# A change to a kernel

A Trainium2 kernel in raw Bass. Each change is traced through the code before it is run; then its result is given, and at the end why.

## The inputs

From the reference program:

~~~python
kernel_name = 'mk_xattn_ffn_d1_seqx_r4_061e3f'
~~~

The reference program's inputs, by name, type and shape:

~~~text
x: float32 [16, 100, 512]
ctx_2048: float32 [16, 361, 512]
itok_BxS_0_1023: int32 [16, 100]
L0_xattn_W_kvc: float32 [512, 128]
L0_xattn_W_dq: float32 [512, 192]
L0_xattn_W_uq: float32 [192, 2048]
L0_xattn_W_qr: float32 [192, 1024]
L0_xattn_W_uk: float32 [128, 2048]
L0_xattn_W_kr: float32 [128, 64]
L0_xattn_W_uv: float32 [128, 2048]
L0_xattn_W_o: float32 [2048, 512]
L0_ffn_gate_w: float32 [1408, 512]
L0_ffn_up_w: float32 [1408, 512]
L0_ffn_down_w: float32 [512, 1408]
L0_ffn_gate_s: float32 [1408]
L0_ffn_up_s: float32 [1408]
L0_ffn_down_s: float32 [512]
~~~

## The kernel

This version passes the check below. Parts that the changes do not touch are left out, as marked.

~~~python
from contextlib import ExitStack
import numpy as np
import concourse.bass as bass
from concourse import mybir
F32 = mybir.dt.float32
F32R = mybir.dt.float32r
I32 = mybir.dt.int32
BF16 = mybir.dt.bfloat16
ALU = mybir.AluOpType
ACT = mybir.ActivationFunctionType
AX = mybir.AxisListType
P = 128
NB, LQ, LK, D = 16, 100, 361, 512
H, HD, R = 16, 128, 64
KVC, QC = 128, 192
LOOKBACK = 8
WIN = LOOKBACK + 1
# ... lines 18 to 21 left out
KC = D // P
TOK = NB * LQ
GQ = 7
GK = GQ * WIN
HALF = P // 2
GR = P
GROUPS = 3
GSTART = (0, 13, 26)
STEP = 40
STEPS = 8
TB = STEP * STEPS
BLOCKS = TOK // TB
BG = STEPS * GROUPS
ALLG = BLOCKS * BG
PERIOD = 5
HH = H // 2
SR = GQ * HH
SK = 2 * SR
LT = 80
NLT = TB // LT
ROW = KVC + R
KT = 3
# ... lines 44 to 55 stand in the diff
    def __call__(self, b, k):
        return b * self.per + k
def build(nc, a):
    with ExitStack() as whole:
        def sb(name, shape, dt=F32, stack=whole):
# ... lines 61 to 67 stand in the diff
        rows = sb("rows", [LT, NLT, D])
        with ExitStack() as plain:
            rowsT32 = sb("rowsT32", [P, KC, TB], F32, plain)
# ... lines 71 to 73 left out
        ln_q = NormStage("lnq", sb, sem, rows, rowsT32, None, ps, ident)
        ln_f = NormStage("lnf", sb, sem, rows, rowsT, four, ps, ident)
# ... lines 76 to 80 left out
        qc_mm = sem("qc_mm")
        ffn = {}
        with ExitStack() as places:
# ... lines 84 to 91 left out
                ffn["raw"] = sb("ffn_raw", [P, IC, WR], F32, plain)
            ffn["lo"] = sb("ffn_lo", [P, IC, WR], F32R, places)
            ffn["hi_front"] = sb("hi_front", [P, FRONT, WR], F32R, places)
            ffn["unread"] = sb("unread", [P, WR], F32, places)
        w = {}
        for name, shape, dt in (
            ("wvo_hi", [P, H, D], F32R), ("wvo_lo", [P, H, D], F32R),
            ("wl_hi", [P, H, P], F32R), ("wl_lo", [P, H, P], F32R), ("wl_2", [P, H, P], F32R),
            ("wr_hi", [P, H, R], F32R), ("wr_lo", [P, H, R], F32R), ("wr_2", [P, H, R], F32R),
# ... lines 101 to 107 stand in the diff
        build_setup(nc, a, w, ps, ident, table, rows, rowsT32, four32, ln_q, qc_mm)
        with ExitStack() as ctx:
            with nc.Block() as block:
                shared = build_attention(nc, block, ctx, a, w, ffn, ps, ident, table, x1, rows, rowsT32, four,
                                         ln_q, ln_f, sums, qc_mm)
                build_ffn(nc, block, ctx, a, ffn, ps, ident, x1, rows, rowsT, four, ln_f, sums, scale, shared,
                          low_mass, low_any, low_flag)
def compress(pe, b, m, w, rowsT, ps, ln, qc_mm):
    pe.wait_ge(ln.hi_ok, Count(NLT)(b, NLT))
    for c in range(KC):
        last = pe.matmul(ps[:, m, 0:TB], w["wdq"][:, c, m * P:(m + 1) * P], rowsT[:, c, :],
                         start=(c == 0), stop=(c == KC - 1))
    last.then_inc(qc_mm, 1)
def build_setup(nc, a, w, ps, ident, table, rows, rowsT, four, ln, qc_mm):
    with ExitStack() as ctx:
        def sb(name, shape, dt=F32, stack=ctx):
            return stack.enter_context(nc.sbuf_tensor(name, shape, dt))
        def sem(name):
            return ctx.enter_context(nc.semaphore(name))
        RAWS = 4
        UQ, UK, UV, QR, WO = 0, 2 * P, 3 * P, 4 * P, 5 * P
        HW = WO + D
        with ExitStack() as plain:
            raw = [sb(f"ctx_raw{i}", [P, KC, TROWS], F32, plain) for i in range(RAWS)]
        lo = [sb(f"ctx_lo{i}", [P, KC, TROWS], F32R) for i in range(RAWS)]
# ... lines 133 to 145 stand in the diff
        part = [sb(f"tab_part{i}", [P, KT, ROW]) for i in range(2)]
        tab = [sb(f"tab{i}", [P, KT, ROW]) for i in range(2)]
        segh = sb("segh", [P, ALLG], I32)
# ... lines 149 to 155 stand in the diff
        sink = sb("sink", [P, KT, R])
        wkv_raw = four[:, :, 0:ROW]
        wkvcT = four[:, :, ROW:ROW + P]
        wkr = sb("wkr", [P, R])
        wkv = sb("wkv", [P, KC, 2 * ROW], F32R)
        hw = [sb(f"head_w{i}", [P, HW]) for i in range(2)]
        w_in, kr_in, seg_in, rk_in, const_in, mask_in = (
            sem(s) for s in ("w_in", "kr_in", "seg_in", "rk_in", "const_in", "mask_in"))
        ctx_in = [sem(f"ctx_in{i}") for i in range(RAWS)]
        hw_in = [sem(f"head_in{i}") for i in range(2)]
        fold, fold_ev, wkv_hi, wkv_lo = (sem(s) for s in ("fold", "fold_ev", "wkv_hi", "wkv_lo"))
        pad, sums, mean, ctx_hi, ctx_lo = (sem(s) for s in ("pad", "sums", "mean", "ctx_hi", "ctx_lo"))
        mm, part_ev, tab_sum, rope_c, rope_s, tab_done = (
            sem(s) for s in ("mm", "part_ev", "tab_sum", "rope_c", "rope_s", "tab_done"))
# ... lines 170 to 176 stand in the diff
                turn(n, 0, n)
            with eng.Fori(1, NB // 4) as q:
                for i in range(4):
                    turn(4 * q + i, q, i)
        with nc.Block() as block:
            @block.sync
            def _(sp):
                def load_ctx(n, i):
                    sp.dma_start(raw[i][:, :, 0:LK], a["ctxT"][bass.ds(n, 1), :, :, :].rearrange("o p c k -> (o p) c k")
                                 ).then_inc(ctx_in[i], 16)
                def load_head(n, i):
                    sp.dma_start(hw[i][:, :], a["head_w"][bass.ds(n, 1), :, :].rearrange("o p c -> (o p) c")
                                 ).then_inc(hw_in[i], 16)
                sp.dma_start(wkvcT, a["wkvcT"].rearrange("p (c k) -> p c k", c=KC)).then_inc(kr_in, 16)
# ... lines 191 to 197 stand in the diff
                load_ctx(1, 1)
                load_head(0, 0)
                sp.dma_start(rows[:, :, :], a["x"][0:TB, :].rearrange("(t p) d -> p t d", p=LT)).then_inc(x_in, 16)
# ... lines 201 to 213 left out
                    sp.wait_ge(r_lo, 2 * n - 2)
                    load_head(n, n % 2)
                sp.wait_ge(const_in, 80)
# ... lines 217 to 222 stand in the diff
                pool.dma_start(w["mask"][:, :], a["mask"]).then_inc(const_in, 16)
                pool.dma_start(w["cosq"][:, :, :], a["cosq"]).then_inc(const_in, 16)
# ... lines 225 to 231 stand in the diff
                    for hf in range(2):
                        pool.tensor_tensor(rc[:, :, 32 * hf:32 * hf + 32], t[:, :, KVC + 32 * hf:KVC + 32 * hf + 32],
                                           cosk[:, :, :], ALU.mult).then_inc(rope_c, 1)
                        pool.tensor_tensor(rs[:, :, 32 * hf:32 * hf + 32],
                                           t[:, :, KVC + 32 - 32 * hf:KVC + 64 - 32 * hf],
                                           sink[:, :, 32 * hf:32 * hf + 32], ALU.mult).then_inc(rope_s, 1)
                    pool.wait_ge(rope_c, 2 * n + 2)
                    pool.wait_ge(rope_s, 2 * n + 2)
                    pool.tensor_tensor(t[:, :, KVC:ROW], rc[:, :, :], rs[:, :, :], ALU.add).then_inc(tab_done, 1)
                    pool.wait_ge(tab_done, n + 1)
                    pool.dma_start(table_rows[bass.ds(n, 1), :, :, :].rearrange("o p t c -> (o p) t c"),
                                   t[:, :, :]).then_inc(tab_out[i % 2], 16)
                    if isinstance(n, int) and n == 0:
                        ln.root(pool, 0)
# ... lines 246 to 256 stand in the diff
                act.wait_ge(fold_ev, 1)
                act.wait_ge(w_in, 16)
                act.activation(wkv[:, :, 0:ROW], wkv_raw[:, :, :], ACT.Copy).then_inc(wkv_hi, 1)
                def high_context(n, q, i):
                    act.wait_ge(ctx_in[i], 16 * (q + 1))
                    if not isinstance(n, int) or n >= 2:
                        act.wait_ge(mm, n - 1)
                    for c in range(KC):
# ... lines 265 to 274 stand in the diff
                    act.activation(part[i % 2][:, :, :], ps[:, b:b + 3, ROW:2 * ROW], ACT.Copy).then_inc(part_ev, 1)
                    act.wait_ge(l_mm, n + 1)
                    for k, name in enumerate(("wl_hi", "wl_2")):
                        act.activation(w[name][:, bass.ds(n, 1), :].rearrange("p o c -> p (o c)"),
                                       ps[:, 6, k * P:(k + 1) * P], ACT.Copy).then_inc(l_hi, 1)
                    act.wait_ge(v_mm, n + 1)
                    act.activation(w["wvo_hi"][:, bass.ds(n, 1), :].rearrange("p o c -> p (o c)"), ps[:, 7, :],
                                   ACT.Copy).then_inc(v_hi, 1)
                    for k, name in enumerate(("wr_hi", "wr_2")):
                        act.activation(w[name][:, bass.ds(n, 1), :].rearrange("p o c -> p (o c)"),
                                       hw[i % 2][:, QR + k * R:QR + (k + 1) * R], ACT.Copy).then_inc(r_hi, 1)
# ... lines 286 to 292 stand in the diff
                turns(act, turn)
                high_weights(NB - 1, NB - 1)
                for t in range(NLT):
                    ln.high(act, 0, t, (0, 1))
            @block.vector
            def _(dve):
                done = [0]
                def link(ins):
                    done[0] += 1
                    ins.then_inc(chain, 1)
                    dve.wait_ge(chain, done[0])
                def key_mask_work():
                    neg = w["neg_all"][:, :].rearrange("p (g j) -> p g j", j=WIN)
                    link(dve.tensor_copy(seghf[:, :], segh[:, :]))
                    link(dve.tensor_tensor(keyh[:, :, :], seghf[:, :].unsqueeze(2).to_broadcast([P, ALLG, WIN]),
                                           joff9[:, :].unsqueeze(1).to_broadcast([P, ALLG, WIN]), ALU.add))
                    link(dve.tensor_scalar(neg, keyh[:, :, :], 0.0, float(LK - 1), ALU.max, ALU.min))
# ... lines 310 to 327 stand in the diff
                                         blocks32[:, :].unsqueeze(1).to_broadcast([P, GROUPS, GK])))
                    dve.memset(done_mark[:, :], 0.0).then_inc(index_ok, 1)
                dve.wait_ge(wkv_hi, 1)
                dve.tensor_tensor(wkv[:, :, ROW:2 * ROW], wkv_raw[:, :, :], wkv[:, :, 0:ROW].bitcast(F32),
                                  ALU.subtract).then_inc(wkv_lo, 1)
                def low_weights(n, q, i):
# ... lines 334 to 337 left out
                    dve.tensor_tensor(tab[i % 2][:, :, :], ps[:, b:b + 3, 0:ROW], part[i % 2][:, :, :],
                                      ALU.add).then_inc(tab_sum, 1)
                    def at(name, rows=slice(0, P)):
                        return w[name][rows, bass.ds(n, 1), :].rearrange("p o c -> p (o c)")
                    dve.wait_ge(l_hi, 2 * n + 2)
                    dve.tensor_tensor(at("wl_lo"), ps[:, 6, 0:P], at("wl_hi").bitcast(F32),
                                      ALU.subtract).then_inc(l_lo, 1)
                    low = slice(R, P)
                    dve.tensor_tensor(at("wl_2", low), ps[low, 6, P:2 * P], at("wl_2", low).bitcast(F32),
                                      ALU.subtract).then_inc(l_lo, 1)
                    dve.wait_ge(v_hi, n + 1)
                    dve.tensor_tensor(at("wvo_lo"), ps[:, 7, :], at("wvo_hi").bitcast(F32),
                                      ALU.subtract).then_inc(v_lo, 1)
                    dve.wait_ge(r_hi, 2 * n + 2)
                    dve.tensor_tensor(at("wr_lo"), hw[i % 2][:, QR:QR + R], at("wr_hi").bitcast(F32),
                                      ALU.subtract).then_inc(r_lo, 1)
                    dve.tensor_tensor(at("wr_2", low), hw[i % 2][low, QR + R:QR + 2 * R],
# ... lines 355 to 362 stand in the diff
                        index_work()
                    if isinstance(n, int):
                        for piece in ((0, 1, 2, 3), (4,), (5,), (6,))[n]:
                            ln.piece(dve, 0, piece, x_in)
# ... lines 367 to 370 left out
            def _(pe):
# ... lines 372 to 377 left out
                def turn(n, q, i):
                    later = not isinstance(n, int)
                    b = 3 * (i % 2)
                    pe.wait_ge(ctx_hi, n + 1)
# ... lines 382 to 390 left out
                    pe.wait_ge(ctx_lo, n + 1)
# ... lines 392 to 408 left out
                pe.wait_ge(tab_sum, NB - 1)
# ... lines 410 to 413 left out
class NormStage:
    def __init__(self, tag, sb, sem, rows, t_hi, t_lo, ps, ident):
        self.rows, self.t_hi, self.t_lo, self.ps, self.ident = rows, t_hi, t_lo, ps, ident
# ... lines 417 to 421 left out
        self.stats_ok, self.power_ok, self.aggr_ok, self.var_ok, self.rstd_ok, self.norm_ok, self.turned, \
            self.hi_ok, self.lo_ok = (
                sem(f"{tag}_{s}") for s in ("stats", "power", "aggr", "var", "rstd", "norm", "turned", "hi", "lo"))
        self.read = self.hi_ok if t_lo is None else self.lo_ok
# ... lines 426 to 428 left out
    def variance(self, dve, b):
# ... lines 430 to 434 left out
        dve.tensor_scalar(self.var[:, :], self.mv[:, :, 1], EPS, None, ALU.add).then_inc(self.var_ok, 1)
# ... lines 436 to 439 left out
    def normalise(self, dve, b, t):
        dve.wait_ge(self.rstd_ok, self.c1(b, 1))
        dve.tensor_scalar(self.rows[:, t, :], self.rows[:, t, :], self.mv[:, t, 0:1],
                          self.rstd[:, t:t + 1], ALU.subtract, ALU.mult).then_inc(self.norm_ok, 1)
# ... lines 444 to 453 left out
    def high(self, act, b, t, banks):
        act.wait_ge(self.turned, self.c4(b, t + 1))
        act.activation(self.t_hi[:, :, t * LT:(t + 1) * LT], self._bank(t, banks), ACT.Copy).then_inc(self.hi_ok, 1)
    def low(self, dve, b, t, banks):
        dve.wait_ge(self.hi_ok, self.c4(b, t + 1))
        cols = slice(t * LT, (t + 1) * LT)
        dve.tensor_tensor(self.t_lo[:, :, cols], self._bank(t, banks), self.t_hi[:, :, cols].bitcast(F32),
                          ALU.subtract).then_inc(self.lo_ok, 1)
    def piece(self, dve, b, n, x_in, loads=1):
        if n == 0:
            dve.wait_ge(x_in, 16 * loads)
# ... lines 465 to 478 left out
class Residual:
    def __init__(self, tag, sem, rows, src, dst):
        self.src, self.dst, self.rows = src, dst, rows
        self.loaded = [sem(f"{tag}_in{i}") for i in range(2)]
        self.summed = sem(f"{tag}_sum")
        self.stored = [sem(f"{tag}_out{i}") for i in range(2)]
    def _tile(self, ap, b, t):
        return ap[bass.ds(b * TB + t * LT, LT), :]
    def load(self, sp, b, t, fresh=False):
# ... lines 488 to 491 left out
    def store(self, sp, b, t):
        sp.wait_ge(self.summed, Count(NLT)(b, t + 1))
        sp.dma_start(self._tile(self.dst, b, t), self.rows[t % 2][:, :]).then_inc(self.stored[t % 2], 16)
    def start(self, sp, b, fresh=False):
# ... lines 496 to 504 left out
    def add(self, dve, b, t, done, bank):
        i = t % 2
        dve.wait_ge(self.loaded[i], b * 32 + 16 * (t // 2) + 16)
        dve.wait_ge(done, Count(NLT)(b, t + 1))
        dve.tensor_tensor(self.rows[i][:, :], bank, self.rows[i][:, :], ALU.add).then_inc(self.summed, 1)
    def finish(self, sp):
        for s in self.stored:
            sp.wait_ge(s, 32 * BLOCKS)
def build_attention(nc, block, ctx, a, w, ffn, ps, ident, table, x1, rows, rowsT, four, ln, ln_f, sums, qc_mm):
    def sb(name, shape, dt=F32, stack=ctx):
        return stack.enter_context(nc.sbuf_tensor(name, shape, dt))
    def sem(name):
        return ctx.enter_context(nc.semaphore(name))
    E = 2 * GROUPS
# ... lines 519 to 524 stand in the diff
    rot = [sb(f"rot{i}", [GR, GROUPS, 2, R]) for i in range(2)]
    rc = sb("rot_c", [GR, GROUPS, R])
    rs = sb("rot_s", [GR, GROUPS, R])
    q_lat = sb("q_lat", [P, 2, TB, HH])
    with ExitStack() as s1:
        pf = [sb(f"prob_wide{i}", [P, E, GK], stack=s1) for i in range(2)]
        pt = [sb(f"probT{i}", [P, GROUPS * SK], stack=s1) for i in range(2)]
    with ExitStack() as s2:
        oT = sb("oT", [P, KC, TB], stack=s2)
    with ExitStack() as s3:
# ... lines 535 to 542 stand in the diff
    sd = [sb(f"score_shift{i}", [P, E, WIN]) for i in range(2)]
    ex = [sb(f"score_exp{i}", [P, E, WIN]) for i in range(2)]
    tot = sb("exp_sum", [P, E])
    inv = sb("exp_inv", [P, E])
    pn = sb("prob", [P, E, WIN])
    res = Residual("res", sem, sums, a["x"], x1)
    x_in, ffn_x_in, tick = sem("x_in"), sem("x1_in"), sem("waited_tick")
    ffn_in = [sem(f"ffn_in{c}") for c in range(IC)]
    whi_ok, wlo_ok = sem("ffn_hi_ok"), sem("ffn_lo_ok")
# ... lines 552 to 557 stand in the diff
        sem(s) for s in ("t_mm", "t_ev", "s_mm", "s_red", "s_scl", "s_max", "s_sub", "s_exp",
                         "s_sum", "s_inv", "s_pn", "pf_ok"))
    p_mm, p_ev, av_mm, lat_ev = (sem(s) for s in ("p_mm", "p_ev", "av_mm", "lat_ev"))
    oh_ok, ol_ok, oh_mm, o_mm, oT_act, oT_dve, bt_mm = (
# ... lines 562 to 568 stand in the diff
    def key_bank(s):
        return 4 if s == 1 else 2
    def q_bank(o):
        return o % 4 if o < 20 else o - 16
    def q_dst(o):
        kind, h = q_out[o]
        return q_lat[:, h % 2, :, h // 2] if kind == "lat" else q_rope[:, :, h]
    def side_tokens(s, side):
# ... lines 577 to 579 left out
        at = side * (GQ - 1)
# ... lines 581 to 591 left out
    def split_high(act, c):
        act.wait_ge(ffn_in[c], 16)
        act.activation(ffn_high(ffn, c), ffn["raw"][:, c, :], ACT.Copy).then_inc(whi_ok, 1)
    def split_low(dve, c):
        dve.wait_ge(whi_ok, c + 1)
        dve.tensor_tensor(ffn["lo"][:, c, :], ffn["raw"][:, c, :], ffn_high(ffn, c).bitcast(F32),
                          ALU.subtract).then_inc(wlo_ok, 1)
    @block.sync
    def _(sp):
        def body(b, first, last):
            sp.wait_ge(ln.turned, c4(b, NLT))
            if not last:
                sp.dma_start(rows[:, :, :], a["x"][bass.ds((b + 1) * TB, TB), :]
                             .rearrange("(t p) d -> p t d", p=LT)).then_inc(x_in, 16)
            else:
                for s in res.stored:
                    sp.wait_ge(s, 32)
                sp.dma_start(rows[:, :, :], x1[0:TB, :].rearrange("(t p) d -> p t d", p=LT)
                             ).then_inc(ffn_x_in, 16)
# ... lines 611 to 633 stand in the diff
            kr = kvg[:, s, :, KVC:ROW]
            pool.wait_ge(gath[s], gathered(b))
            if s >= 2:
                pool.wait_ge(tr_mm, c8(b, s - 1))
            if s >= 1 or not first:
                pool.wait_ge(rot_ok, c8(b, s))
            pool.tensor_tensor(rc[:, :, :].rearrange("p g (h r) -> p g h r", h=2),
                              kr.rearrange("p g (h r) -> p g h r", h=2),
                              w["cosq"][:, bass.ds(ph, GROUPS), :].unsqueeze(2)
                              .to_broadcast([GR, GROUPS, 2, R // 2]), ALU.mult).then_inc(rot_cs, 1)
            for hf in range(2):
                pool.tensor_tensor(rs[:, :, 32 * hf:32 * hf + 32], kr[:, :, 32 - 32 * hf:64 - 32 * hf],
                                  w["sinq"][:, bass.ds(ph, GROUPS), 32 * hf:32 * hf + 32],
                                  ALU.mult).then_inc(rot_cs, 1)
            pool.wait_ge(rot_cs, c24(b, 3 * s + 3))
            pool.tensor_tensor(rot[s % 2][:, :, :, :], rc[:, :, :].unsqueeze(2).to_broadcast([GR, GROUPS, 2, R]),
                              rs[:, :, :].unsqueeze(2).to_broadcast([GR, GROUPS, 2, R]), ALU.add).then_inc(rot_ok, 1)
# ... lines 651 to 677 stand in the diff
        for c in range(IC):
            pool.dma_start(ffn["raw"][:, c, :], a["ffn_w"][c]).then_inc(ffn_in[c], 16)
    @block.tensor
    def _(pe):
        def query(b, o):
            kind, h = q_out[o]
# ... lines 684 to 695 left out
        def turn_keys(b, s):
            pe.wait_ge(rot_ok, c8(b, s + 1))
            if s >= 2:
                pe.wait_ge(t_ev, c8(b, 1 if s == 2 else s))
                pe.wait_ge(tr_ev, c8(b, 1 if s == 2 else s))
# ... lines 701 to 714 left out
        def mask_and_rope(b, s):
            pe.wait_ge(tr_ev, c8(b, s + 1))
# ... lines 717 to 727 left out
        def latent(b, s):
            pe.wait_ge(t_ev, c8(b, s + 1))
# ... lines 730 to 737 left out
        def turn_probs(b, s):
            pe.wait_ge(idx_ok, 1)
            pe.wait_ge(pf_ok, c8(b, s + 1))
            if s >= 1:
                pe.wait_ge(p_ev, c16(b, 2 * s))
            for g in range(GROUPS):
                for e in range(2):
                    for side in range(2):
                        lo = side * HALF
                        at = g * SK + e * SR
# ... lines 748 to 750 left out
        def values(b, s):
# ... lines 752 to 759 left out
            last.then_inc(av_mm, 1)
# ... lines 761 to 822 left out
    def _(act):
        def split_compressed(b):
            for m, dst in enumerate((qc_hi, q2_hi)):
                act.wait_ge(qc_mm, c2(b, m + 1))
                act.activation(dst[:, :], ps[:, m, 0:TB], ACT.Copy).then_inc(qc_hi_ok, 1)
        def take_rope_keys(b, s):
            act.wait_ge(tr_mm, c8(b, s + 1))
            if s >= 2:
                act.wait_ge(s_mm, c16(b, 2 * s - 2))
            act.activation(ktr[s % 2][:, :], ps[:, key_bank(s) + 1, 0:GROUPS * GR], ACT.Copy).then_inc(tr_ev, 1)
        def take_latent_keys(b, s):
            act.wait_ge(t_mm, c8(b, s + 1))
            act.activation(ktn[s % 2][:, :], ps[:, key_bank(s), 0:GROUPS * GR], ACT.Copy).then_inc(t_ev, 1)
        def exps(b, s):
            act.wait_ge(s_sub, c8(b, s + 1))
            act.activation(ex[s % 2][:, :, :], sd[s % 2][:, :, :], ACT.Exp).then_inc(s_exp, 1)
        def take_probs(b, s):
            act.wait_ge(p_mm, c8(b, s + 1))
            for side in range(2):
                act.activation(pt[s % 2][side * HALF:side * HALF + GK, :], ps[0:GK, 4 + side, 0:GROUPS * SK],
                               ACT.Copy).then_inc(p_ev, 1)
        def take_values(b, s):
            act.wait_ge(av_mm, c8(b, s + 1))
            for side in range(2):
                if side:
                    act.wait_ge(lat_ev, c16(b, 2 * s + 1))
                act.activation(
                    side_tokens(s, side), ps[:, 6 + side, 0:GROUPS * SK].rearrange("p (g e r) -> p g e r", g=GROUPS, e=2),
                    ACT.Copy).then_inc(lat_ev, 1)
        def high_latent(b, h):
# ... lines 853 to 855 left out
            act.activation(o_hi[h % 2][:, :], q_lat[:, h % 2, :, h // 2], ACT.Copy).then_inc(oh_ok, 1)
        def body(b, first, last):
            if first:
                split_compressed(b)
            for o in range(0, len(q_out), 2):
# ... lines 861 to 864 left out
                act.activation(q_dst(o), ps[:, q_bank(o), 0:TB], ACT.Copy).then_inc(q_act, 1)
# ... lines 866 to 900 left out
            for m in (0, 2):
                act.activation(oT[:, m, :], ps[:, 4 + m, 0:TB], ACT.Copy).then_inc(oT_act, 1)
        blocks_of(act, body)
    @block.vector
    def _(dve):
        def split_compressed(b):
            for m, (hi, lo) in enumerate(((qc_hi, qc_lo), (q2_hi, q2_lo))):
                dve.wait_ge(qc_hi_ok, c2(b, m + 1))
                dve.tensor_tensor(lo[:, :], ps[:, m, 0:TB], hi[:, :].bitcast(F32),
                                  ALU.subtract).then_inc(qc_lo_ok, 1)
        def window(b, s):
# ... lines 912 to 917 left out
            dve.scalar_tensor_tensor(
# ... lines 919 to 922 left out
                op0=ALU.mult, op1=ALU.add).then_inc(s_scl, 1)
            dve.wait_ge(s_scl, c8(b, s + 1))
            dve.tensor_reduce(mx[:, :], sa[:, :, :], AX.X, ALU.max).then_inc(s_max, 1)
            dve.wait_ge(s_max, c8(b, s + 1))
            dve.tensor_tensor(sd[s % 2][:, :, :], sa[:, :, :],
                              mx[:, :].unsqueeze(2).to_broadcast([P, E, WIN]),
                              ALU.subtract).then_inc(s_sub, 1)
        def probs(b, s):
            dve.wait_ge(s_exp, c8(b, s + 1))
            dve.tensor_reduce(tot[:, :], ex[s % 2][:, :, :], AX.X, ALU.add).then_inc(s_sum, 1)
            dve.wait_ge(s_sum, c8(b, s + 1))
            dve.reciprocal(inv[:, :], tot[:, :]).then_inc(s_inv, 1)
            dve.wait_ge(s_inv, c8(b, s + 1))
            dve.tensor_tensor(pn[:, :, :], ex[s % 2][:, :, :],
                              inv[:, :].unsqueeze(2).to_broadcast([P, E, WIN]),
                              ALU.mult).then_inc(s_pn, 1)
            dve.wait_ge(s_pn, c8(b, s + 1))
            if s >= 2:
                dve.wait_ge(p_mm, c8(b, s - 1))
            dve.tensor_tensor(
# ... lines 943 to 945 left out
                .to_broadcast([P, E, GQ, WIN]), ALU.mult).then_inc(pf_ok, 1)
        def low_latent(b, h):
# ... lines 948 to 950 left out
            dve.tensor_tensor(o_lo[h % 2][:, :], q_lat[:, h % 2, :, h // 2], o_hi[h % 2][:, :].bitcast(F32),
                              ALU.subtract).then_inc(ol_ok, 1)
# ... lines 953 to 993 left out
def build_ffn(nc, block, ctx, a, ffn, ps, ident, x1, rows, rowsT, four, ln, sums, scale, attention,
              low_mass, low_any, low_flag):
    def sem(name):
        return ctx.enter_context(nc.semaphore(name))
    w_lo, h_hi, h_lo, act_g, hf, oT = (ffn[s] for s in ("lo", "h_hi", "h_lo", "silu", "hidden", "yT"))
    xT_hi, xT_lo = rowsT, four
    attn_res, attn_turn_back, attn_add_back, x_in, split_high, split_low, wlo_ok = attention
    s_in, tail_in, tail_out = sem("scale_in"), sem("tail_in"), sem("tail_out")
    mass_ok, any_step, any_mm, flag_ok = (sem(s) for s in ("mass_ok", "any_step", "any_mm", "flag_ok"))
    res = Residual("fres", sem, sums, x1, a["out"])
    g_mm, u_mm, silu_ok, hf_ok, hh_ok, hl_ok, d_mm, d_act, d_dve, y_mm = (
        sem(s) for s in ("g_mm", "u_mm", "silu_ok", "hf_ok", "hh_ok", "hl_ok", "d_mm", "d_act", "d_dve", "y_mm"))
    cI, c4, c2 = Count(IC), Count(NLT), Count(2)
    @block.sync
    def _(sp):
        def body(b, first, last):
            if not last:
                sp.wait_ge(ln.turned, c4(b, NLT))
                sp.dma_start(rows[:, :, :], x1[bass.ds((b + 1) * TB, TB), :]
                             .rearrange("(t p) d -> p t d", p=LT)).then_inc(x_in, 16)
# ... lines 1014 to 1024 left out
        sp.wait_ge(ln.turned, NLT * BLOCKS)
# ... lines 1026 to 1029 left out
        for t in range(2, NLT):
            sp.wait_ge(res.summed, NLT * (BLOCKS - 1) + t + 1)
            sp.dma_start(tail[1][t * LT:(t + 1) * LT, :], rows[:, t, :]).then_inc(tail_out, 16)
        for s in res.stored:
            sp.wait_ge(s, 32 * (BLOCKS - 1) + 16)
# ... lines 1035 to 1043 left out
    def _(pe):
# ... lines 1045 to 1060 left out
        def body(b, first, last_block, some_low):
            pe.wait_ge(ln.lo_ok, c4(b, NLT))
            for c in range(IC):
# ... lines 1064 to 1080 left out
                for which, done in ((0, g_mm), (1, u_mm)):
                    product(which, "hi", xT_hi, KC - 1, start=False, stop=True).then_inc(done, 1)
# ... lines 1083 to 1087 left out
            for m in range(KC):
# ... lines 1089 to 1107 left out
                product("hi", h_hi, IC - 1, start=False, stop=True).then_inc(d_mm, 1)
# ... lines 1109 to 1121 left out
    def _(act):
# ... lines 1123 to 1130 left out
        def high(b, c):
            act.wait_ge(hf_ok, cI(b, c + 1))
            act.activation(h_hi[:, c, :], hf[:, c % 2, :], ACT.Copy).then_inc(hh_ok, 1)
# ... lines 1134 to 1165 left out
    def _(dve):
# ... lines 1167 to 1171 left out
        def low(b, c):
            dve.wait_ge(hh_ok, cI(b, c + 1))
            dve.tensor_tensor(h_lo[:, c, :], hf[:, c % 2, :], h_hi[:, c, :].bitcast(F32),
                              ALU.subtract).then_inc(hl_ok, 1)
        def add_back(b, t):
            res.add(dve, b, t, y_mm, ps[0:LT, 6 + t % 2, :])
        def body(b, first, last):
            for c in range(IC):
# ... lines 1180 to 1183 left out
                dve.scalar_tensor_tensor(out=hf[:, c % 2, :], in0=ps[:, 2 + c % 2, 0:TB],
                                         scalar=scale[:, IC + c:IC + c + 1], in1=act_g[:, c % 2, :],
                                         op0=ALU.mult, op1=ALU.mult).then_inc(hf_ok, 1)
# ... lines 1187 to 1199 left out
            for m in range(KC):
# ... lines 1201 to 1204 left out
                if m % 2:
                    dve.wait_ge(d_mm, c4(b, m + 1))
                    dve.tensor_scalar(oT[:, m, :], ps[:, 4 + m % 2, 0:TB],
                                      scale[:, 2 * IC + m:2 * IC + m + 1], None, ALU.mult).then_inc(d_dve, 1)
# ... lines 1209 to 1211 left out
            if last:
# ... lines 1213 to 1215 left out
                for t in range(2, NLT):
                    dve.wait_ge(y_mm, c4(b, t + 1))
                    dve.tensor_tensor(rows[:, t, :], ps[0:LT, 6 + t % 2, :], rows[:, t, :],
                                      ALU.add).then_inc(res.summed, 1)
# ... lines 1220 to 1224 left out
def constants():
    import numpy as np
    f = np.float32
    half = R // 2
    inv_freq = (1.0 / (f(10000.0) ** (np.arange(half, dtype=f) / f(half)))).astype(f)
    ang = np.arange(LK, dtype=f)[:, None] * inv_freq
    cos, sin = np.cos(ang).astype(f), np.sin(ang).astype(f)
    kpos = np.minimum(np.arange(TROWS), LK - 1).reshape(KT, P).T
    first = np.array([s * STEP + g for s in range(TOK // STEP) for g in GSTART])
    side = np.arange(P) // HALF
# ... lines 1235 to 1253 stand in the diff
           L0_xattn_W_uk, L0_xattn_W_kr, L0_xattn_W_uv, L0_xattn_W_o, L0_ffn_gate_w, L0_ffn_up_w,
           L0_ffn_down_w, L0_ffn_gate_s, L0_ffn_up_s, L0_ffn_down_s):
    import numpy as np
    import concourse.bacc as bacc
# ... lines 1258 to 1268 stand in the diff
    arrays["wkr"] = np.asarray(L0_xattn_W_kr)
    arrays["wdq"] = twice(np.asarray(L0_xattn_W_dq).reshape(KC, P, QC).transpose(1, 0, 2))
    uq = twice(np.asarray(L0_xattn_W_uq).reshape(QC, H, HD).transpose(1, 2, 0))
    uk = np.asarray(L0_xattn_W_uk).reshape(KVC, H, HD).transpose(1, 2, 0)
    uv = np.asarray(L0_xattn_W_uv).reshape(KVC, H, HD).transpose(1, 2, 0)
    qr = np.asarray(L0_xattn_W_qr).reshape(QC, H, R).transpose(1, 0, 2)
    arrays["head_w"] = np.concatenate([uq, uk, uv, qr[:, :P], np.concatenate([qr[:, P:], qr[:, P:]], 1),
                                       np.asarray(L0_xattn_W_o).reshape(H, HD, D)], -1)
    gate, up = (np.asarray(m).reshape(IC, P, KC, P).transpose(0, 3, 2, 1).reshape(IC, P, KC * P)
                for m in (L0_ffn_gate_w, L0_ffn_up_w))
# ... lines 1279 to 1285 stand in the diff
        aps[name] = nc.dram_tensor(name + "_dram", arrays[name].shape, mybir.dt.from_np(arrays[name].dtype),
                                   kind="ExternalInput").ap()
    aps["out"] = nc.dram_tensor("out_dram", [TOK, D], F32, kind="ExternalOutput").ap()
    build(nc, aps)
    r = run_bass_kernel_spmd(nc, [{name + "_dram": v for name, v in arrays.items()}], core_ids=[0])
    return r.results[0]["out_dram"].reshape(NB, LQ, D)
~~~

## The check

Each version is built for the chip and then run in the instruction-level simulator with its race detector on. The run must end, and the outputs must be finite and agree with the reference within bounds. A version can fail by a data race, a semaphore race, a deadlock, NaN or inf, wrong values, a read of memory that it has not written, or a refusal by the build. The simulator fills memory that was never written with NaN and refuses most reads of bytes that still belong to an earlier tile. The race detector takes semaphore waits and drains, with what follows from them, as order. Queue order serves between TensorE's matmuls and transposes, except in the row-tile case below; on another engine it does not order a compute instruction's write after an earlier compute instruction's read, whatever the distance. It also counts as data races, when nothing orders them, two engines on one PSUM bank and 32-partition quadrant, reads included; two matmuls from different row tiles of one tiling mode into one bank and quadrant; and two Pool instructions in which different Q7 cores both read or both write the same 16 partitions, the cores being counted from each operand's start partition. A wait on an engine's compute instruction covers its earlier compute instructions. Most reads of SBUF or PSUM bytes last written under another tensor's name are refused, padding included.

## Change 1, to the kernel above

~~~diff
--- before.py
+++ after.py
@@ -44,12 +44,17 @@
 TROWS = KT * P
 SLOTS = STEPS
 FAR = -2.0 ** 127
+MEANS = WIN
+FIRST_ROW = LOOKBACK
+WTOK = 2 * GQ * GROUPS
+WSTEPS = 3
+WROWS = WSTEPS * WTOK
+WSETS = (STEPS + WSTEPS - 1) // WSTEPS
 IC = INTER // P
 WR = 2 * KC * P + D
 FRONT = 7
 EARLY = 3
 AHEAD = 3
-WR = 2 * KC * P + D
 class Count:
     def __init__(self, per):
         self.per = per
@@ -61,7 +66,7 @@
             return stack.enter_context(nc.sbuf_tensor(name, shape, dt))
         def sem(name):
             return whole.enter_context(nc.semaphore(name))
-        table = nc.dram_tensor("kv_table", [NB * TROWS, ROW], F32, kind="Internal").ap()
+        table = nc.dram_tensor("kv_table", [FIRST_ROW + NB * TROWS, ROW], F32, kind="Internal").ap()
         x1 = nc.dram_tensor("x1_rows", [TOK, D], F32, kind="Internal").ap()
         ps = whole.enter_context(nc.psum_tensor("ps", [P, 8, 512], F32))
         ident = sb("ident", [P, P])
@@ -101,7 +106,7 @@
             ("wdq", [P, KC, 2 * P], F32),
             ("mask", [P, GK], F32), ("other", [P, P], BF16), ("blocks", [P, GROUPS * GK], BF16),
             ("cosq", [GR, PERIOD * GROUPS, R // 2], F32),
-            ("sinq", [GR, PERIOD * GROUPS, R], F32), ("idx_all", [GR, ALLG], I32),
+            ("sinq", [GR, PERIOD * GROUPS, R], F32), ("idx_all", [WROWS, BLOCKS * WSETS], I32),
             ("neg_all", [P, ALLG * WIN], F32),
         ):
             w[name] = sb(name, shape, dt)
@@ -133,13 +138,11 @@
         hi = [sb("ctx_hi0", [P, KC, TROWS], F32R)]
         ksum = [sb(f"ctx_sum{i}", [P, KC]) for i in range(2)]
         with ExitStack() as index:
-            segp = sb("segp", [GR, ALLG], I32, index)
-            base = sb("row_base", [GR, ALLG], F32, index)
-            joff = sb("joff", [GR, 1], F32, index)
-            segf = sb("segf", [GR, ALLG], F32, index)
-            key = sb("key", [GR, ALLG], F32, index)
-            empty = sb("empty", [GR, ALLG], F32, index)
-            over = sb("over", [GR, ALLG], F32, index)
+            segw = sb("segw", [WROWS, BLOCKS * WSETS], I32, index)
+            base = sb("row_base", [WROWS, BLOCKS * WSETS], F32, index)
+            segf = sb("segf", [WROWS, BLOCKS * WSETS], F32, index)
+            empty = sb("empty", [WROWS, BLOCKS * WSETS], F32, index)
+            over = sb("over", [WROWS, BLOCKS * WSETS], F32, index)
             other32 = sb("other32", [P, P], F32, index)
             blocks32 = sb("blocks32", [P, GK], F32, index)
         hi.append(sb("ctx_hi1", [P, KC, TROWS], F32R))
@@ -149,7 +152,7 @@
         seghf = sb("seghf", [P, ALLG])
         joff9 = sb("joff9", [P, WIN])
         keyh = sb("keyh", [P, ALLG, WIN])
-        zero = sb("zero", [P, KC, TROWS - LK - 1])
+        zero = sb("zero", [P, KC, TROWS - LK - MEANS])
         rc = sb("rope_cos", [P, KT, R])
         rs = sb("rope_sin", [P, KT, R])
         cosk = sb("cosk", [P, KT, R // 2])
@@ -170,7 +173,7 @@
         tab_out = [sem(f"tab_out{i}") for i in range(2)]
         l_mm, l_hi, l_lo, v_mm, v_hi, v_lo, r_hi, r_lo = (
             sem(s) for s in ("l_mm", "l_hi", "l_lo", "v_mm", "v_hi", "v_lo", "r_hi", "r_lo"))
-        chain, x_in = sem("index_chain"), sem("first_rows_in")
+        chain, x_in, front_in = sem("index_chain"), sem("first_rows_in"), sem("front_rows")
         index_ok, done_mark = sem("index_ok"), sb("done_mark", [1, 1])
         def turns(eng, turn, first=0):
             for n in range(4):
@@ -191,7 +194,7 @@
                 sp.dma_start(wkr[:, :], a["wkr"]).then_inc(kr_in, 16)
                 sp.dma_start(wkv_raw[:, :, 0:KVC], a["wkvc"]).then_inc(w_in, 16)
                 load_ctx(0, 0)
-                for dst, name in ((segp, "segp"), (segh, "segh"), (base, "row_base"), (joff, "joff"), (joff9, "joff9")):
+                for dst, name in ((segw, "segw"), (segh, "segh"), (base, "row_base"), (joff9, "joff9")):
                     sp.dma_start(dst[:, :], a[name]).then_inc(seg_in, 16)
                 sp.dma_start(other32[:, :], a["other"]).then_inc(mask_in, 16)
                 sp.dma_start(blocks32[:, :], a["blocks"]).then_inc(mask_in, 16)
@@ -217,6 +220,9 @@
             @block.gpsimd
             def _(pool):
                 pool.memset(zero[:, :, :], 0.0).then_inc(pad, 1)
+                pool.wait_ge(pad, 1)
+                pool.dma_start(table[0:FIRST_ROW, :].rearrange("r (q c) -> (r q) c", c=FIRST_ROW * ROW // P),
+                               zero[:, 0, 0:FIRST_ROW * ROW // P]).then_inc(front_in, 16)
                 pool.dma_start(cosk[:, :, :], a["cosk"]).then_inc(rk_in, 16)
                 pool.dma_start(sink[:, :, :], a["sink"]).then_inc(rk_in, 16)
                 pool.dma_start(ident[:, :], a["ident"]).then_inc(const_in, 16)
@@ -225,7 +231,7 @@
                 pool.dma_start(w["sinq"][:, :, :], a["sinq"]).then_inc(const_in, 16)
                 pool.dma_start(w["wdq"][:, :, :], a["wdq"]).then_inc(const_in, 16)
                 pool.wait_ge(rk_in, 32)
-                table_rows = table.rearrange("(b t p) c -> b p t c", t=KT, p=P)
+                table_rows = table[FIRST_ROW:, :].rearrange("(b t p) c -> b p t c", t=KT, p=P)
                 def rope(n, q, i):
                     t = tab[i % 2]
                     pool.wait_ge(tab_sum, n + 1)
@@ -246,11 +252,12 @@
                 turns(pool, rope)
                 for i in range(2):
                     pool.wait_ge(tab_out[i], 16 * (NB // 2))
+                pool.wait_ge(front_in, 16)
             @block.scalar
             def _(act):
                 act.wait_ge(pad, 1)
                 for half in (*lo, hi[0]):
-                    act.activation(half[:, :, LK + 1:TROWS], zero[:, :, :], ACT.Copy)
+                    act.activation(half[:, :, LK + MEANS:TROWS], zero[:, :, :], ACT.Copy)
                 act.wait_ge(fold, 1)
                 act.activation(wkv_raw[:, :, KVC:ROW], ps[:, 7, 0:KC * R].rearrange("p (c r) -> p c r", c=KC),
                                ACT.Copy).then_inc(fold_ev, 1)
@@ -265,10 +272,12 @@
                         act.activation(hi[i % 2][:, c, 0:LK], raw[i][:, c, 0:LK], ACT.Copy,
                                        accum_out=ksum[i % 2][:, c:c + 1]).then_inc(sums, 1)
                     act.wait_ge(sums, KC * (n + 1))
-                    act.activation(raw[i][:, :, LK:LK + 1], ksum[i % 2][:, :].rearrange("p (c o) -> p c o", o=1),
+                    act.activation(raw[i][:, :, LK:LK + MEANS],
+                                   ksum[i % 2][:, :].unsqueeze(2).to_broadcast([P, KC, MEANS]),
                                    ACT.Copy, scale=1.0 / LK).then_inc(mean, 1)
                     act.wait_ge(mean, n + 1)
-                    act.activation(hi[i % 2][:, :, LK:LK + 1], raw[i][:, :, LK:LK + 1], ACT.Copy).then_inc(ctx_hi, 1)
+                    act.activation(hi[i % 2][:, :, LK:LK + MEANS], raw[i][:, :, LK:LK + MEANS],
+                                   ACT.Copy).then_inc(ctx_hi, 1)
                 def high_weights(n, i):
                     act.wait_ge(mm, n + 1)
                     b = 3 * (i % 2)
@@ -286,7 +295,7 @@
                 def turn(n, q, i):
                     if isinstance(n, int) and n == 1:
                         act.wait_ge(index_ok, 1)
-                        act.activation(hi[1][:, :, LK + 1:TROWS], zero[:, :, :], ACT.Copy)
+                        act.activation(hi[1][:, :, LK + MEANS:TROWS], zero[:, :, :], ACT.Copy)
                     high_context(n, q, i)
                     if not isinstance(n, int) or n >= 1:
                         high_weights(n - 1, i - 1)
@@ -310,18 +319,16 @@
                     link(dve.tensor_tensor(neg, neg, keyh[:, :, :], ALU.not_equal))
                     link(dve.tensor_scalar(neg, neg, NEG, None, ALU.mult))
                 def index_work():
-                    dve.wait_ge(seg_in, 80)
-                    link(dve.tensor_copy(segf[:, :], segp[:, :]))
-                    link(dve.tensor_scalar(key[:, :], segf[:, :], joff[:, 0:1], 0.0, ALU.add, ALU.max))
-                    link(dve.tensor_scalar(key[:, :], key[:, :], float(LK - 1), None, ALU.min))
+                    dve.wait_ge(seg_in, 64)
+                    link(dve.tensor_copy(segf[:, :], segw[:, :]))
                     link(dve.tensor_scalar(empty[:, :], segf[:, :], 0.0, None, ALU.is_lt))
                     link(dve.tensor_scalar(over[:, :], segf[:, :], float(LK - 1 + LOOKBACK), None, ALU.is_gt))
                     link(dve.tensor_tensor(empty[:, :], empty[:, :], over[:, :], ALU.add))
-                    link(dve.tensor_scalar(over[:, :], key[:, :], -1.0, float(LK), ALU.mult, ALU.add))
+                    link(dve.tensor_scalar(over[:, :], segf[:, :], -1.0, float(LK + LOOKBACK), ALU.mult, ALU.add))
                     link(dve.tensor_tensor(over[:, :], over[:, :], empty[:, :], ALU.mult))
-                    link(dve.tensor_tensor(key[:, :], key[:, :], over[:, :], ALU.add))
-                    link(dve.tensor_tensor(key[:, :], key[:, :], base[:, :], ALU.add))
-                    link(dve.tensor_copy(w["idx_all"][:, :], key[:, :]))
+                    link(dve.tensor_tensor(segf[:, :], segf[:, :], over[:, :], ALU.add))
+                    link(dve.tensor_tensor(segf[:, :], segf[:, :], base[:, :], ALU.add))
+                    link(dve.tensor_copy(w["idx_all"][:, :], segf[:, :]))
                     dve.wait_ge(mask_in, 32)
                     link(dve.tensor_copy(w["other"][:, :], other32[:, :]))
                     link(dve.tensor_copy(w["blocks"][:, :].rearrange("p (g k) -> p g k", g=GROUPS),
@@ -355,8 +362,8 @@
                                       at("wr_2", low).bitcast(F32), ALU.subtract).then_inc(r_lo, 1)
                 def turn(n, q, i):
                     dve.wait_ge(ctx_hi, n + 1)
-                    dve.tensor_tensor(lo[i][:, :, 0:LK + 1], raw[i][:, :, 0:LK + 1], hi[i % 2][:, :, 0:LK + 1].bitcast(F32),
-                                      ALU.subtract).then_inc(ctx_lo, 1)
+                    dve.tensor_tensor(lo[i][:, :, 0:LK + MEANS], raw[i][:, :, 0:LK + MEANS],
+                                      hi[i % 2][:, :, 0:LK + MEANS].bitcast(F32), ALU.subtract).then_inc(ctx_lo, 1)
                     if not isinstance(n, int) or n >= 1:
                         low_weights(n - 1, q, i - 1)
                     if isinstance(n, int) and n == 0:
@@ -519,6 +526,7 @@
     sides = (slice(0, HALF), slice(HALF, P))
     qc_hi, qc_lo, q2_hi, q2_lo = (four[:, i, :] for i in range(4))
     kvg = sb("gathered", [GR, SLOTS, GROUPS, ROW])
+    win = [sb(f"key_rows{i}", [WROWS, WIN * ROW]) for i in range(2)]
     ktn = [sb(f"key_latT{i}", [P, GROUPS * GR]) for i in range(2)]
     ktr = [sb(f"key_ropeT{i}", [P, GROUPS * GR]) for i in range(2)]
     q_rope = sb("q_rope", [P, TB, HH])
@@ -535,8 +543,8 @@
         o_hi = [sb(f"o_hi{i}", [P, TB], F32R, stack=s3) for i in range(2)]
         o_lo = [sb(f"o_lo{i}", [P, TB], F32R, stack=s3) for i in range(2)]
     ctx.enter_context(nc.sbuf_tensor("shared_space", [P, 2 * E * GK + 2 * GROUPS * SK + 32], F32))
-    idx = sb("idx", [GR, BG], I32)
-    waited = sb("waited", [GR, STEPS])
+    idx = sb("idx", [WROWS, WSETS], I32)
+    waited = sb("waited", [WROWS, WSETS])
     sc = sb("score", [P, E, WIN])
     sa = sb("score_scaled", [P, E, WIN])
     mx = sb("score_max", [P, E])
@@ -552,6 +560,7 @@
     qc_hi_ok, qc_lo_ok, q_mm, q_act, q_dve = (
         sem(s) for s in ("qc_hi_ok", "qc_lo_ok", "q_mm", "q_act", "q_dve"))
     idx_ok, rot_cs, rot_ok = (sem(s) for s in ("idx_ok", "rot_cos_sin", "rot_ok"))
+    win_in = [sem(f"key_rows_in{i}") for i in range(WSETS)]
     gath = [sem(f"gathered{i}") for i in range(SLOTS)]
     tr_mm, tr_ev = sem("tr_mm"), sem("tr_ev")
     t_mm, t_ev, s_mm, s_red, s_scl, s_max, s_sub, s_exp, s_sum, s_inv, s_pn, pf_ok = (
@@ -562,7 +571,9 @@
         sem(s) for s in ("oh_ok", "ol_ok", "oh_mm", "o_mm", "oT_act", "oT_dve", "bt_mm"))
     c1, c2, c4, c8, c16, c12, c24 = (Count(n) for n in (1, 2, NLT, STEPS, 16, 12, 24))
     def gathered(b):
-        return 16 * GROUPS * (b + 1)
+        return 16 * 2 * GROUPS * (b + 1)
+    def rows_in(b):
+        return 16 * (b + 1)
     q_out = [("lat", h) for h in range(H)] + [("rope", h) for h in range(HH)]
     def tiles_at(s):
         return {STEPS - 3: (0, 1), STEPS - 2: (2, 3)}.get(s, ())
@@ -611,23 +622,40 @@
             if not first:
                 res.rest(sp, b - 1)
             res.start(sp, b, fresh=first)
+            if first:
+                for s in range(STEPS):
+                    spread(0, s, True)
+            if not last:
+                for s in range(STEPS):
+                    spread(b + 1, s, False)
+        def spread(b, s, first):
+            k = s // WSTEPS
+            if s == 0:
+                sp.wait_ge(win_in[k], rows_in(b))
+            if not first:
+                sp.wait_ge(av_mm, c8(b - 1, s + 1))
+            if s and s % WSTEPS == 0:
+                sp.wait_ge(win_in[k], rows_in(b))
+            for g in range(GROUPS):
+                for side in range(2):
+                    at = (s % WSTEPS) * WTOK + (2 * g + side) * GQ
+                    sp.dma_start(kvg[side * HALF:side * HALF + GK, s, g, :], win[k % 2][at:at + GQ, :]
+                                 ).then_inc(gath[s], 16)
         blocks_of(sp, body)
     @block.gpsimd
     def _(pool):
-        def gather(b, s, first=False):
-            if not first:
-                pool.wait_ge(av_mm, c8(b - 1, s + 1))
-                pool.tensor_tensor(waited[:, s:s + 1], ident[:, 0:1], ident[:, 0:1], ALU.add).then_inc(tick, 1)
-            elif s == 0:
-                pool.tensor_tensor(waited[:, s:s + 1], ident[:, 0:1], ident[:, 0:1], ALU.add).then_inc(tick, 1)
-            for g in range(GROUPS):
-                k = s * GROUPS + g
-                pool.indirect_dma_start(
-                    out=kvg[:, s, g, :], out_offset=None, in_=table,
-                    in_offset=bass.IndirectOffsetOnAxis(ap=idx[:, k:k + 1], axis=0),
-                ).then_inc(gath[s], 16)
+        def gather(b, k):
+            if k == 2:
+                for s in range(WSTEPS):
+                    pool.wait_ge(gath[s], gathered(b))
+            pool.tensor_tensor(waited[:, k:k + 1], ident[0:WROWS, 0:1], ident[0:WROWS, 0:1], ALU.add).then_inc(tick, 1)
+            n = WTOK * min(WSTEPS, STEPS - WSTEPS * k)
+            pool.indirect_dma_start(
+                out=win[k % 2][0:n, :], out_offset=None, in_=table,
+                in_offset=bass.IndirectOffsetOnAxis(ap=idx[0:n, k:k + 1], axis=0),
+            ).then_inc(win_in[k], 16)
         def load_index(b):
-            pool.tensor_copy(idx[:, :], w["idx_all"][:, bass.ds(b * BG, BG)]).then_inc(idx_ok, 1)
+            pool.tensor_copy(idx[:, :], w["idx_all"][:, bass.ds(b * WSETS, WSETS)]).then_inc(idx_ok, 1)
             pool.wait_ge(idx_ok, c1(b, 1))
         def rotate(b, s, first):
             ph = ((b * STEPS + s) % PERIOD) * GROUPS
@@ -651,27 +679,23 @@
         def body(b, first, last):
             if first:
                 load_index(0)
-                gather(0, 0, True)
-                gather(0, 1, True)
+                gather(0, 0)
+                gather(0, 1)
                 rotate(0, 0, True)
-                gather(0, 2, True)
                 rotate(0, 1, True)
-                for s in (3, 4):
-                    gather(0, s, True)
-                rotate(0, 2, True)
-                for s in range(3, STEPS):
-                    if s + 2 < STEPS:
-                        gather(0, s + 2, True)
+                gather(0, 2)
+                for s in range(2, STEPS):
                     rotate(0, s, True)
             else:
                 for s in range(STEPS):
                     rotate(b, s, False)
             if not last:
+                pool.wait_ge(tick, Count(WSETS)(b, WSETS))
+                load_index(b + 1)
+                gather(b + 1, 0)
+                gather(b + 1, 1)
                 ln.root(pool, b + 1)
-                pool.wait_ge(tick, Count(STEPS)(b, 1))
-                load_index(b + 1)
-                for s in range(STEPS):
-                    gather(b + 1, s)
+                gather(b + 1, 2)
         blocks_of(pool, body)
         ln_f.root(pool, 0)
         pool.wait_ge(av_mm, BLOCKS * STEPS)
@@ -1235,19 +1259,22 @@
     slot = np.minimum(np.arange(P) % HALF, GK - 1)
     tok = first[None, :] + (side * GQ + slot // WIN)[:, None]
     qpos = tok[:, :PERIOD * GROUPS] % LQ
+    at = np.arange(WROWS)
+    step = np.minimum(WSTEPS * np.arange(WSETS)[None, :] + (at // WTOK)[:, None], STEPS - 1)
+    begin = np.array(GSTART)[at % WTOK // (2 * GQ)] + at % (2 * GQ)
+    wintok = np.concatenate([(b * STEPS + step) * STEP + begin[:, None] for b in range(BLOCKS)], 1)
     row = np.arange(P) % HALF // HH
     rowtok = first[None, :] + (side * GQ + np.minimum(row, GQ - 1))[:, None]
     same = row[:, None] == (np.arange(GK) // WIN)[None, :]
     query = np.arange(P)[:, None] % HALF
     other = (query < GQ) & (query != row[None, :])
     blocks = (query < GQ) & (query == (np.arange(GK) // WIN)[None, :])
-    return tok, rowtok, {
+    return wintok, rowtok, {
         "ident": np.eye(P, dtype=f),
         "mask": same.astype(f), "other": other.astype(f), "blocks": np.where(blocks, f(FAR), f(0)),
         "cosk": cos[kpos], "sink": np.concatenate([-sin[kpos], sin[kpos]], -1),
         "cosq": cos[qpos], "sinq": np.concatenate([sin[qpos], -sin[qpos]], -1),
-        "row_base": (tok // LQ * TROWS).astype(f),
-        "joff": (slot % WIN - LOOKBACK).astype(f)[:, None],
+        "row_base": (wintok // LQ * TROWS).astype(f),
         "joff9": np.broadcast_to((np.arange(WIN) - LOOKBACK).astype(f), (P, WIN)),
     }
 def kernel(x, ctx_2048, itok_BxS_0_1023, L0_xattn_W_kvc, L0_xattn_W_dq, L0_xattn_W_uq, L0_xattn_W_qr,
@@ -1258,11 +1285,11 @@
     from concourse.bass_utils import run_bass_kernel_spmd
     def twice(m):
         return np.concatenate([m, m[..., P:]], -1)
-    tok, rowtok, arrays = constants()
+    wintok, rowtok, arrays = constants()
     seg = np.asarray(itok_BxS_0_1023).reshape(TOK)
     arrays["x"] = np.asarray(x).reshape(TOK, D)
     arrays["ctxT"] = np.asarray(ctx_2048).reshape(NB, LK, KC, P).transpose(0, 3, 2, 1)
-    arrays["segp"] = seg[tok]
+    arrays["segw"] = seg[wintok]
     arrays["segh"] = seg[rowtok]
     arrays["wkvc"] = np.asarray(L0_xattn_W_kvc).reshape(KC, P, KVC).transpose(1, 0, 2)
     arrays["wkvcT"] = np.asarray(L0_xattn_W_kvc).T
@@ -1279,7 +1306,7 @@
     arrays["ffn_w"] = np.concatenate([gate, up, np.asarray(L0_ffn_down_w).T.reshape(IC, P, D)], -1)
     arrays["ffn_scale"] = np.concatenate(
         [np.asarray(m).reshape(-1, P).T for m in (L0_ffn_gate_s, L0_ffn_up_s, L0_ffn_down_s)], -1)
-    nc = bacc.Bacc("TRN2", target_bir_lowering=False, num_devices=1)
+    nc = bacc.Bacc("TRN2", target_bir_lowering=False, num_devices=1, dynamic_dma_scratch_size=4096)
     aps = {}
     for name in arrays:
         arrays[name] = np.ascontiguousarray(arrays[name])
~~~

### Trace

1. The hunks, in order.
 - Constants: MEANS=9, FIRST_ROW=8, WTOK=42, WSTEPS=3, WROWS=126, WSETS=3; a duplicate `WR` goes.
 - `table` gains 8 front rows. `idx_all` becomes [126, 15].
 - Setup index tensors: `segp`, `joff` and `key` go, `segw` [126, 15] comes. `zero` is [P, 4, 14].
 - `front_in` is added, with a Pool DMA of zeros into the table's front and a final wait. `table_rows` starts at row 8.
 - The context halves carry nine mean rows instead of one; padding starts at column 370.
 - `index_work` is rewritten; `seg_in` is awaited at 64.
 - Attention: `win` [126, 1728] twice, `idx` and `waited` [126, 3], `win_in` (three semaphores), and `gathered` counts 96 per block.
 - SP gains `spread`, copying `win` into `kvg`; Pool's `gather` fills `win`; Pool's body order and `tick` wait change.
 - Host arrays `segw` and `row_base` follow `wintok`; DMA scratch is 4096.

2. Front rows. `table[0:FIRST_ROW, :]` split with c = 8*192/128 = 12 gives 8*16 = 128 rows of 12, and `zero[:, 0, 0:12]` is [128, 12], inside 14 columns. `pool.wait_ge(pad, 1)` orders the memset before the DMA, and `pool.wait_ge(front_in, 16)` ends Pool's setup. The rows are landed before attention.

3. Mean and padding rows. Mean columns are 361..369, padding 370..383: 14 columns, the width of `zero`. DVE's `lo` subtraction covers 0:370. The wider mean write into `raw` stays outside the columns 0:361 that `load_ctx` fills. `hi[1]` is still padded after `index_ok`. Every one of the 384 columns has a writer.

4. Index values. Does a window starting at `segf + base` hold keys seg-8..seg? Key k of batch n sits at table row 8+384n+k, so key seg-8 sits at 384n+seg, which is the index. For seg=0 in batch 0 the rows are 0..8, starting in the zeroed front. For seg=3 in batch 1 the first rows are the padding of batch 0, finite, with `neg_all` masking. For seg=368 the window ends at key 368, a mean row. For an empty window, segf + (369 - segf) = 369 gives keys 361..369, exactly the nine mean rows, all with rope position 360 by `kpos`. The values agree with the old scheme.

5. `seg_in`: four loads (segw, segh, row_base, joff9) give 64, and the wait is 64. Each chained operation passes through `link`. No count is missing in the printed lines.

6. Token order. Row `at` of set k: step min(3k+at//42, 7), group at%42//14, offset at%14. `spread` uses at = (s%3)*42+(2g+side)*7. For s=4, g=1, side=1: 42+21=63; 63//42=1 so step 4 in set 1, and 63%42=21 gives group 1, offset 7. That matches side 1's first query. For s=7, g=2, side=1: at=42+35=77, ending at 84, and set 2 gathers n = 42*min(3, 2) = 84 rows. The source rows were all gathered.

7. `win` reuse. Set 2 overwrites `win[0]`; `gather(b, 2)` first waits `gath[0..2]` at 96(b+1), the completion of all copies that read set 0. `gather(b+1, 0)` and `gather(b+1, 1)` come after the eight rotates of block b, each behind its `gath[s]` wait, so both buffers are free. SP waits `win_in[k]` at 16(b+1) before reading. Each set has its own semaphore, so two DMAs in flight do not share a count; on `gath[s]` six DMAs share, but waits ask for the full 96 of that block, and the next block's six start only after `av_mm` of that step.

8. `idx` reuse. `tick` reaches 3b+3 by the last gather of block b, so the wait is met. The tick is issued before its gather, so alone it would not prove the read of `idx` over. The rotates' waits on `gath[3..7]` follow SP's `win_in` waits, including set 2, which is completion of every gather. `load_index(b+1)` is ordered.

9. Does a cycle arise? In block 0, SP waits `ln.turned`, calls `res.start`, then spreads all steps; Pool issues sets 0 and 1, rotates 0 and 1, then waits `gath[0..2]` for set 2. SP spreads steps 0, 1, 2 needing only set 0, then 3..5 with set 1, then waits set 2. That advances. For block 1, SP waits `av_mm` c8(0, s+1), produced by PE from rotates of block 0 already fed; Pool's `ln.root` for block 1 stands before set 2 and after sets 0 and 1, none of which needs it. The body of `start` is left out, so its own waits are not judged. No cycle shows.

10. DMA shapes. The destination is [63, 192] and the source [7, 1728]: 12096 elements each, in the same order. Source partitions step in dim 0 only and the destination likewise, which meets the Trainium skill's DMA rule on partitions ("DMA: Bandwidth & Descriptors"). Whether the builder accepts two shapes, and whether the gather takes 1728 elements from a 192-wide `table`, rests on builder behaviour that is not settled here.

11. Who now writes all of `kvg` before it is read? The old gather wrote `out=kvg[:, s, g, :]`, all 128 partitions, with the host's slot list clamped by `min(P % HALF, GK - 1)` so partitions 63 and 127 got a copy of slot 62. The new writer is `kvg[side * HALF:side * HALF + GK, s, g, :]`. With HALF=64 and GK=63, side 0 writes partitions 0..62 and side 1 writes 64..126. Partitions 63 and 127 are skipped for every s and g. The diff adds no memset of `kvg`, and the old code needed none.

12. Are those partitions read? `rotate` has `kr = kvg[:, s, :, KVC:ROW]`, all 128 partitions, and `pool.tensor_tensor(rc[:, :, :]...` takes it whole, with `rc` of GR=128 rows. At rotate(0, 0) Pool waits `gath[0]` at 96, which counts the six copies and says nothing of partitions 63 and 127. Their bytes are untouched, or hold setup data under another tensor's name; the check refuses the latter and fills the former with NaN. The failure needs no particular timing. If NaN passed on, `rot` rows 63 and 127 would enter PE's transposes of the keys.

13. Remaining places. `waited` and `ident[0:WROWS, 0:1]` agree at 126 partitions and start at 0. `win` adds 13,824 bytes per partition and the smaller scratch returns some; the whole total cannot be formed. `spread(b+1, s)` over `kvg` waits `av_mm`, as the old gather did.

14. Weighing. Indices, counts and buffer reuse close. The certain fault is the two uncovered partitions of `kvg`, first read by Pool in rotate(0, 0). A builder refusal over DMA shapes would come earlier but is only possible. The forecast is a read of bytes that `kvg` never had written.

Verdict before the run: it reads memory that it has not written, or goes out of bounds (chance of passing: 5 in 100).

### Result

The version read memory that it had not written, or went out of bounds.

~~~text
RuntimeError: Attempt to read data for sbuf tensor gathered (id: 92) accessed memory that's potentially conflicting with
  - ctx_lo0 (line 129, 
~~~

## Trying a fix

Steps 11 and 12 found this: `gathered` in the message is `kvg`, whose unwritten rows 63 and 127 still belong to setup's `ctx_lo0`; the message is cut after line 129. A repair must fill both once, finitely, before `rotate(0, 0)`; DMAs can start there.

~~~diff
--- before.py
+++ after.py
@@ -562,4 +562,5 @@
     idx_ok, rot_cs, rot_ok = (sem(s) for s in ("idx_ok", "rot_cos_sin", "rot_ok"))
     win_in = [sem(f"key_rows_in{i}") for i in range(WSETS)]
+    edge_in = sem("edge_rows_in")
     gath = [sem(f"gathered{i}") for i in range(SLOTS)]
     tr_mm, tr_ev = sem("tr_mm"), sem("tr_ev")
@@ -624,4 +625,8 @@
             res.start(sp, b, fresh=first)
             if first:
+                for lo in (GK, HALF + GK):
+                    sp.dma_start(kvg[lo:lo + 1, :, :, :].rearrange("p s g c -> p (s g c)"),
+                                 table[0:SLOTS * GROUPS, :].rearrange("(o r) c -> o (r c)", o=1)
+                                 ).then_inc(edge_in, 16)
                 for s in range(STEPS):
                     spread(0, s, True)
@@ -682,4 +687,5 @@
                 gather(0, 0)
                 gather(0, 1)
+                pool.wait_ge(edge_in, 32)
                 rotate(0, 0, True)
                 rotate(0, 1, True)
~~~

Each DMA moves 24 * 192 = 4608 finite table elements, one whole `kvg` partition. Pool waits for both completions, 32, before its first read, and PE follows through `rot_ok`. Later spreads leave these rows intact. No SBUF is added; one semaphore is. The remaining risk is a second fault hidden behind the first, in left-out key or value products or in timing of the shared `gath` counts. Chance of passing: 77 in 100.

The patched version failed with a data race.

~~~text
RaceCondition: Single-core race (core 0)
WRITE(rot1) without proper synchronization with prior op READ(rot1) which is PE instruction #889, but this WRITE is only synchronized with PE instructions through #841.
Prior Instruction I-2649 :  PE Matmult wait:S[tr_ev]>=7 out=[dt.float32@ps_set+1536:[[4096, 128], [1, 128]]] in=[dt.float32@ident_set:[[128, 128], [1, 128]], dt.float32@rot1_set:[[384, 128], [1, 128]]] start_tensor_calc=True stop_tensor_calc=True is_transpose=True tile_size=(128, 128) tile_position=(0, 0) 
Current Instruction I-1810 :  PL TensorTensor wait:S[rot_cos_sin]>=R[Pool_tmp_1807] out=[dt.float32@rot1_set:[[384, 128], [1, 384]]] in=[dt.float32@rot_c_set:[[192, 128], [64, 3], [0, 2], [1, 64]], dt.float32@rot_s_set:[[192, 128], [64, 3], [0, 2], [1, 64]]] op=AluOpType.add  update:S[rot_ok]++1
~~~

### A second try, on top of the first

The read of unwritten rows is gone, and a second fault of the change now shows. PE's transpose waits `tr_ev` at 7, so it is step 7 of block 0 and reads `rot[1]`. Pool's `rot1` write has a register-held count and fits `rotate(1, 1)`. It is ordered after PE only through #841, while the read is #889. `rotate` waits `tr_mm` only for s >= 2. The old Pool `gather(1, 7)` waited `av_mm` at 8 before block 1's rotates; now SP's `spread` waits, and the `gath[0]` to `gath[2]` waits carry `av_mm` only to 3. Step s = 0 has the same gap with step 6's `rot[0]`. A repair must wait for the transposes two steps back: `c8(b, s - 1)` gives 8b - 1 and 8b.

~~~diff
--- before.py
+++ after.py
@@ -667,5 +667,5 @@
             kr = kvg[:, s, :, KVC:ROW]
             pool.wait_ge(gath[s], gathered(b))
-            if s >= 2:
+            if s >= 2 or not first:
                 pool.wait_ge(tr_mm, c8(b, s - 1))
             if s >= 1 or not first:
~~~

Every rotate after the first two now waits for the last transposes of its own `rot` buffer, across blocks too. Those transposes need only rotates that Pool issued earlier, so no cycle arises. `rc` and `rs` stay ordered by `rot_ok`; `idx` and `win` by SP's waits on `win_in` and Pool's on `gath`. The risk is another order that the old `av_mm` waits supplied to left-out lines, or a later numeric fault. Chance of passing: 77 in 100.

The patched version passed the check.

The passing run confirms both tries together; the patched version was not run on a chip. The patch cures both faults.

Two claims go too far. "Those transposes need only rotates" is false: `turn_keys` also has `pe.wait_ge(t_ev, ...)`. The gap at s = 0 guesses at left-out lines: the reported race was on `rot1`, though rotate(1, 0) stands earlier.

## Why change 1 failed

The first rule comes from the check: most reads of bytes last written under another tensor's name are refused. Before the change `gather` filled all 128 partitions of `kvg`, which protected the full-height read.

Harm on a chip is unclear: stale bytes would enter key rows 63 and 127, whose use lies in left-out matmul lines.

The second rule is that a write must be ordered, by waits or what follows from them, after another engine's earlier read of the same bytes. Before the change, Pool's gathers for the next block waited `av_mm` for all steps, and so ordered the `rot` buffers as well as `kvg`. The change moved those waits to SP, where the rotates inherit only part of them. The condition `if s >= 2 or not first:` supplies the missing order on Pool itself.

The trace in hindsight. The forecast was right about the first failure. Steps 11 and 12 decided it.

Step 14 is false in "Indices, counts and buffer reuse close". The second run showed that reuse of `rot[1]` across blocks does not close. Step 13 followed the `av_mm` waits moved from Pool for `kvg` alone; no step asked what else they ordered on Pool. The patched version adds a `tr_mm` wait and does not have this fault.

Step 10's doubt about DMA shapes is settled: the kernel was built and passed the check with those copies and gathers in place. Step 9 left `start` unjudged because its lines are left out; the passing run shows no deadlock there.

To carry over. When a full-height gather is replaced by copies into slices, compare the union of written partitions with the widest read. When waits move with it to another engine, check every buffer the old engine reused under them, such as `rot`.
